# A change to a kernel

A Trainium2 kernel in Tile. Each change is traced through the code before it is run; then its result is given, and at the end why.

## The reference

~~~python
import numpy as np
import jax
import jax.numpy as jnp
def _softmax(x, axis=-1):
    return jax.nn.softmax(x, axis=axis)
def _gelu(x):
    return jax.nn.gelu(x, approximate=True)
def _silu(x):
    return jax.nn.silu(x)
def _sigmoid(x):
    return jax.nn.sigmoid(x)
def _layernorm(x, axis=-1, eps=1e-05):
    m = jnp.mean(x, axis=axis, keepdims=True)
    v = jnp.var(x, axis=axis, keepdims=True)
    return (x - m) / jnp.sqrt(v + eps)
def _scatter_add(tgt, idx, src, axis=0):
    return tgt.at[idx].add(src)
def _segment_sum(src, seg, n):
    return jax.ops.segment_sum(src, seg, n)
kernel_name = 'mk_gnn_preln_d1_gnn_r8_e6f850'
def setup_inputs(seed: int=0):
    np.random.seed(seed)
    _w = jnp.asarray
    def _rec_inputs():
        import jax
        import jax.numpy as jnp
        _gk = jax.random.key(seed)
        x = -0.000202 + 1 * jax.random.normal(jax.random.fold_in(_gk, 1), (12500, 128), jnp.float32)
        _s = jax.random.randint(jax.random.fold_in(_gk, 2), (200000,), 0, 12500, jnp.int32)
        _d = jax.random.randint(jax.random.fold_in(_gk, 3), (200000,), 0, 12500, jnp.int32)
        _loop = jnp.arange(12500, dtype=jnp.int32)
        src = jnp.concatenate([_s, _d, _loop])
        dst = jnp.concatenate([_d, _s, _loop])
        _o = jnp.argsort(dst, stable=True)
        src = src[_o]
        dst = dst[_o]
        edge_attr_20 = -8.62073e-06 + 0.999901 * jax.random.normal(jax.random.fold_in(_gk, 12), (412500, 20), jnp.float32)
        edge_weight = jax.random.uniform(jax.random.fold_in(_gk, 13), (412500,), jnp.float32, 0.0, 0.999999)
        return (x, src, dst, edge_attr_20, edge_weight)
    x, src, dst, edge_attr_20, edge_weight = _rec_inputs()
    def _L0_gnn_setup():
        import jax, jax.numpy as jnp
        import numpy as np
        N_ATOMS = 6250
        N_EDGES = 200000
        N_ATOM_BASIS = 128
        N_RBF = 20
        N_FILTERS = 128
        LOG2 = 0.6931471805599453
        def ssp(x):
            return jax.nn.softplus(x) - LOG2
        key = jax.random.key(seed)
        ks = jax.random.split(key, 16)
        x = jax.random.normal(ks[0], (N_ATOMS, N_ATOM_BASIS), dtype=jnp.float32)
        f_ij = jax.random.normal(ks[1], (N_EDGES, N_RBF), dtype=jnp.float32)
        rcut_ij = jax.random.uniform(ks[2], (N_EDGES,), dtype=jnp.float32)
        idx_i = jnp.sort(jax.random.randint(ks[3], (N_EDGES,), 0, N_ATOMS))
        idx_j = jax.random.randint(ks[4], (N_EDGES,), 0, N_ATOMS)
        s = lambda fi: 1.0 / np.sqrt(fi)
        W_in2f = jax.random.normal(ks[5], (N_ATOM_BASIS, N_FILTERS), dtype=jnp.float32) * s(N_ATOM_BASIS)
        W_f1 = jax.random.normal(ks[6], (N_RBF, N_FILTERS), dtype=jnp.float32) * s(N_RBF)
        b_f1 = jnp.zeros((N_FILTERS,), dtype=jnp.float32)
        W_f2 = jax.random.normal(ks[7], (N_FILTERS, N_FILTERS), dtype=jnp.float32) * s(N_FILTERS)
        b_f2 = jnp.zeros((N_FILTERS,), dtype=jnp.float32)
        W_o1 = jax.random.normal(ks[8], (N_FILTERS, N_ATOM_BASIS), dtype=jnp.float32) * s(N_FILTERS)
        b_o1 = jnp.zeros((N_ATOM_BASIS,), dtype=jnp.float32)
        W_o2 = jax.random.normal(ks[9], (N_ATOM_BASIS, N_ATOM_BASIS), dtype=jnp.float32) * s(N_ATOM_BASIS)
        b_o2 = jnp.zeros((N_ATOM_BASIS,), dtype=jnp.float32)
        return {'x': x, 'f_ij': f_ij, 'rcut_ij': rcut_ij, 'idx_i': idx_i, 'idx_j': idx_j, 'W_in2f': W_in2f, 'W_f1': W_f1, 'b_f1': b_f1, 'W_f2': W_f2, 'b_f2': b_f2, 'W_o1': W_o1, 'b_o1': b_o1, 'W_o2': W_o2, 'b_o2': b_o2}
    _L0_gnn_all = _L0_gnn_setup()
    _L0_gnn_in = {k: v for k, v in _L0_gnn_all.items() if k in ('W_in2f', 'W_f1', 'b_f1', 'W_f2', 'b_f2', 'W_o1', 'b_o1', 'W_o2', 'b_o2')}
    del _L0_gnn_all
    return {'x': x, 'src': src, 'dst': dst, 'edge_attr_20': edge_attr_20, 'edge_weight': edge_weight, 'L0_gnn_W_in2f': _L0_gnn_in['W_in2f'], 'L0_gnn_W_f1': _L0_gnn_in['W_f1'], 'L0_gnn_b_f1': _L0_gnn_in['b_f1'], 'L0_gnn_W_f2': _L0_gnn_in['W_f2'], 'L0_gnn_b_f2': _L0_gnn_in['b_f2'], 'L0_gnn_W_o1': _L0_gnn_in['W_o1'], 'L0_gnn_b_o1': _L0_gnn_in['b_o1'], 'L0_gnn_W_o2': _L0_gnn_in['W_o2'], 'L0_gnn_b_o2': _L0_gnn_in['b_o2']}
def reference(x, src, dst, edge_attr_20, edge_weight, L0_gnn_W_in2f, L0_gnn_W_f1, L0_gnn_b_f1, L0_gnn_W_f2, L0_gnn_b_f2, L0_gnn_W_o1, L0_gnn_b_o1, L0_gnn_W_o2, L0_gnn_b_o2):
    import jax
    import jax.numpy as jnp
    def _L0_gnn_ref(x, f_ij, rcut_ij, idx_i, idx_j, W_in2f, W_f1, b_f1, W_f2, b_f2, W_o1, b_o1, W_o2, b_o2):
        import jax, jax.numpy as jnp
        import numpy as np
        N_ATOMS = 6250
        N_EDGES = 200000
        N_ATOM_BASIS = 128
        N_RBF = 20
        N_FILTERS = 128
        LOG2 = 0.6931471805599453
        def ssp(x):
            return jax.nn.softplus(x) - LOG2
        h = x @ W_in2f
        Wij = ssp(f_ij @ W_f1 + b_f1) @ W_f2 + b_f2
        Wij = Wij * rcut_ij[:, None]
        x_ij = h[idx_j] * Wij
        agg = jax.ops.segment_sum(x_ij, idx_i, num_segments=h.shape[0])
        out = ssp(agg @ W_o1 + b_o1) @ W_o2 + b_o2
        return out
    h = jnp.maximum(_layernorm(x, axis=-1), 0.0)
    x = x + _L0_gnn_ref(h, edge_attr_20, edge_weight, src, dst, L0_gnn_W_in2f, L0_gnn_W_f1, L0_gnn_b_f1, L0_gnn_W_f2, L0_gnn_b_f2, L0_gnn_W_o1, L0_gnn_b_o1, L0_gnn_W_o2, L0_gnn_b_o2)
    return x
~~~

## The kernel

This version passes the check below. Parts that the changes do not touch are left out, as marked.

~~~python
from contextlib import ExitStack
import concourse.bass as bass
import concourse.tile as tile
from concourse import mybir
from concourse.ap import dram_disjoint_views
from concourse.masks import make_identity
from concourse._compat import with_exitstack
F32 = mybir.dt.float32
BF16 = mybir.dt.bfloat16
F16 = mybir.dt.float16
I32 = mybir.dt.int32
AF = mybir.ActivationFunctionType
ALU = mybir.AluOpType
PSUM = bass.MemoryType.PSUM
P = 128
TG = 16
CH = 512
NCHUNK = TG * P // CH
QT = CH // P
SEGS = (88, 40, 30, 14, 14, 8, 8)
XK = 300
RW = P + 1
VIEWS = 16
BG = 8
ZR = 8
ZN = 1
WR = 32
UT = 6
BIG = float(1 << 11)
EPS = 1e-5
FIRST = 64
DIRECT = 6
LONE = 3
NEAR = 2 * P
def ceil_div(a, b):
    return -(-a // b)
# ... lines 37 to 57 left out
):
    nc = tc.nc
    N, D = x.shape
    NG, _, RBF, _ = f_t.shape
    NT = NG * TG
    assert D == P and src_t.shape == (P, NT)
    NTILE = ceil_div(N, P)
    SUMT = ceil_div(N + P, P)
    parts = next(n for n in range(3, SUMT + 1) if SUMT % n == 0)
    const = ctx.enter_context(tc.tile_pool(name="const", bufs=1))
    NBLK = NTILE
    NFLAG = 6 * len(SEGS) + 11
    QB = QT * NBLK
    assert sum(SEGS) == NG
    NCH = ceil_div(n_edges, CH)
    class Segment:
        def __init__(self, k):
            self.g0 = sum(SEGS[:k])
            self.c0 = self.g0 * NCHUNK
            self.c1 = min((self.g0 + SEGS[k]) * NCHUNK, NCH)
            own = [c * CH * N // n_edges for c in (self.c0, self.c1)]
            self.b0 = max(0, own[0] - P // 2) // (P * BG) * BG
# ... lines 80 to 82 left out
            def low(m):
                return max(0, int(m - 5 * m ** 0.5)) // ZR * ZR
            self.low = low(mean)
            self.low_last = low(mean * (N % P or P) / P)
            self.rows = self.row(NBLK)
            self.table = tc.dram_tile([self.rows, RW], F32, name=f"slots{k}")
            self.views = dram_disjoint_views(self.table[:, :], VIEWS + 1)
            self.clears = []
            self.cleared = self.c0 + (self.c1 - self.c0) // 2 if k == 0 else self.c0
        def tiles(self, b):
            return self.T + (self.b0 <= b < self.b1)
        def row(self, b):
            return (b * self.T + min(max(b - self.b0, 0), self.b1 - self.b0)) * P
    def sbuf(name, shape, dtype=F32):
        return const.tile(shape, dtype, name=name)
    def spread(t, n):
        return t[:, None, :].to_broadcast([t.shape[0], n, P])
    QN = QT * P
    NQ = ceil_div(N, QN)
    NC = NG * NCHUNK
    NPART = ceil_div(NC, P)
    WP = 3 * WR
# ... lines 105 to 109 left out
    for c in range(NC):
        n = c * CH * N // n_edges
        table_of.append(0 if n < QN - NEAR - P else min(n // QN, NQ - 1) + 1)
    ident = sbuf("ident", [P, P])
    eps = sbuf("eps", [P, 1])
# ... lines 115 to 122 left out
    before = sbuf("before", [P, P])
# ... lines 124 to 127 left out
    after = sbuf("after", [P, P], F16)
# ... lines 129 to 140 left out
    ln = ctx.enter_context(tc.tile_pool(name="ln", bufs=2))
    state = ctx.enter_context(tc.tile_pool(name="state", bufs=1))
    early_room = state.tile([P, NTILE * P], F32, name="early_room", tag="agg")
# ... lines 144 to 147 left out
    rows_at = NPART * CH * 3 // 2 + CH
    assert DIRECT < NPART
    dst_near = early_room[:, CH:(DIRECT + 1) * CH].bitcast(I32).rearrange("p (k e) -> p k e", e=CH)
    heads = [slice(0, FIRST), slice(FIRST, NC)]
    shifts = [sbuf(f"shift{i}", [1, h.stop - h.start], I32) for i, h in enumerate(heads)]
    def early_row(k):
        return early_room[0:1, rows_at + k * NC:rows_at + (k + 1) * NC]
    first = early_row(0).bitcast(I32)
    base, last_w, strays, kept_in = (early_row(k) for k in range(1, 5))
    def load_x(q):
        n = min(QT, NTILE - q * QT)
        full = min(n, N // P - q * QT)
        xb = ln.tile([P, QT, P], F32, name="xb")
        i0 = int(q == 0)
        if full < n:
            nc.vector.memset(xb[:, full:n, :], 0.0)
            nc.sync.dma_start(xb[:N % P, full, :], x[q * QN + full * P:N, :])
        if full:
            nc.sync.dma_start(xb[:, i0:full, :], x[q * QN + i0 * P:q * QN + full * P, :]
                              .rearrange("(c p) f -> p c f", p=P))
        return xb
    def near_load(a, b):
        nc.sync.dma_start(dst_near[:, a:b, :],
                          dst_c[a:b, :][None, :, :].to_broadcast([P, b - a, CH]))
    def near_check():
        row = dst_near[0:1, :, :].rearrange("p k e -> p (k e)")
        over = early_row(5)[:, 1:2]
        for i, op in enumerate((ALU.max, ALU.min)):
            nc.vector.tensor_reduce(over, row, axis=mybir.AxisListType.X, op=op)
            nc.vector.tensor_scalar(bad[:, NFLAG - 4 - i:NFLAG - 3 - i], over,
                                    float(P - 1) if i == 0 else 0.0, None,
                                    op0=ALU.is_gt if i == 0 else ALU.is_lt)
            yield
    def first_load(i):
        h = heads[i]
        nc.sync.dma_start(first[:, h], dst_c[h, 0:1].rearrange("c o -> o c"))
    def bounds(i, engine):
        h = heads[i]
        c0 = h.start
        while c0 < h.stop:
            t = table_of[c0]
            c1 = next((c for c in range(c0, h.stop) if table_of[c] != t), h.stop)
            engine.memset(base[:, c0:c1], float(tables[t][0]))
            engine.memset(last_w[:, c0:c1], float(tables[t][1] - WR))
            c0 = c1
            yield
    def shift(i):
        h = heads[i]
        nc.vector.tensor_sub(strays[:, h], first[:, h], base[:, h])
        nc.vector.tensor_scalar(kept_in[:, h], strays[:, h], 0.0, None, op0=ALU.max)
        nc.vector.tensor_tensor(kept_in[:, h], kept_in[:, h], last_w[:, h], op=ALU.min)
        nc.vector.tensor_copy(shifts[i], kept_in[:, h])
        nc.vector.tensor_tensor(strays[:, h], strays[:, h], kept_in[:, h], op=ALU.not_equal)
        nc.vector.tensor_reduce(bad[:, NFLAG - 1 - i:NFLAG - i], strays[:, h],
                                axis=mybir.AxisListType.X, op=ALU.max)
    def part_load(k):
        c0, n = parts_c[k]
        nc.sync.dma_start(dc[k][:n, :], dst_c[c0:c0 + n, :])
    def relative(k):
        n = parts_c[k][1]
        d0 = ln.tile([P, 1], F32, name="d0")
        nc.vector.tensor_copy(d0[:n, :], dc[k][:n, 0:1])
        nc.vector.tensor_scalar(rel[:n, k, :], dc[k][:n, :], d0[:n, :], None, op0=ALU.subtract)
    def rel_store(k):
        c0, n = parts_c[k]
        nc.sync.dma_start(rel_d[c0:c0 + n, :], rel[:n, k, :])
    def ranges(psum):
        ends = ln.tile([P, 2, NPART], F32, name="ends", bufs=1)
# ... lines 216 to 224 left out
        worst = ln.tile([P, 1], F32, name="worst_rel", bufs=1)
        nc.vector.tensor_reduce(worst, ends, axis=mybir.AxisListType.XY, op=ALU.max)
        nbad = psum.tile([P, QT, P], F32, name="nbad", tag="acc")[:1, 0, :1]
        nc.tensor.matmul(nbad, worst, ones, start=True, stop=True)
        nc.vector.tensor_copy(bad[:, NFLAG - 3:NFLAG - 2], nbad)
    def constants():
# ... lines 231 to 251 left out
        part_load(0)
        near_load(3, DIRECT)
        make_identity(nc, ident)
        for _ in bounds(0, nc.gpsimd):
# ... lines 256 to 277 left out
        for t in range(QT):
            nc.vector.memset(turn[:, :, t:t + 1], -1.0 if t % 2 else 1.0)
        nc.vector.tensor_scalar(prow_i, prow_i, 7, None, op0=ALU.logical_shift_right)
        nc.vector.tensor_copy(prow, prow_i)
        nc.vector.scalar_tensor_tensor(after, ident, BIG, after, op0=ALU.mult, op1=ALU.add)
        nc.vector.tensor_scalar(rest_of, after, -1.0, 1.0, op0=ALU.mult, op1=ALU.add)
    def biases(psum):
        nc.vector.tensor_scalar(nbf1, bf1, -1.0, None, op0=ALU.mult)
        b12 = psum.tile([P, QT, P], F32, name="b12", tag="v", bufs=3)[:, 0, :]
        nc.tensor.matmul(b12, bf1.to_broadcast([P, P]), wf2, start=True, stop=True)
        nc.vector.tensor_add(bf12, b12, bf2)
    def late_loads():
        nc.sync.dma_start(wo1, w_o1)
        nc.sync.dma_start(wo2, w_o2)
        nc.sync.dma_start(bo1, b_o1[:, None])
        nc.sync.dma_start(bo2, b_o2[None, :].to_broadcast([P, P]))
    def late_biases(psum):
        nc.vector.tensor_scalar(nbo1, bo1, -1.0, None, op0=ALU.mult)
        b12 = psum.tile([P, QT, P], F32, name="b12_out", tag="acc")[:, 0, :]
        nc.tensor.matmul(b12, bo1.to_broadcast([P, P]), wo2, start=True, stop=True)
        nc.vector.tensor_add(bo2, b12, bo2)
    early = {}
    quads = []
    def make_h(q, psum, first=False):
        n = min(QT, NTILE - q * QT)
        i0 = int(q == 0)
        if first:
            i0, n = 0, 1
        xb = x_first if first else early.pop(q, None)
        if xb is None:
            xb = load_x(q)
            for _ in range(3):
                yield
        st = ln.tile([P, QT, 6], F32, name="st")
        mv = ln.tile([P, QT, 2], F32, name="mv")
# ... lines 313 to 315 left out
        rs = ln.tile([P, QT], F32, name="rs")
# ... lines 317 to 319 left out
        ve = ln.tile([P, QT], F32, name="ve")
        nc.vector.tensor_scalar(ve[:, i0:n], mv[:, i0:n, 1], EPS, -0.5, op0=ALU.add, op1=ALU.mult)
        r2 = ln.tile([P, QT], F32, name="r2")
# ... lines 323 to 330 left out
        xps = psum.tile([P, QT, P], F32, name="xps", tag="acc")
        for i in range(i0, n):
            nc.tensor.transpose(xps[:, i, :], xb[:, i, :], ident)
        xT = ln.tile([P, QT, P], F32, name="xT")
        nc.scalar.activation(xT[:, i0:n, :], xps[:, i0:n, :], AF.Relu)
        yield
        hps = psum.tile([P, QT, P], F32, name="hps", tag="acc")
        for i in range(i0, n):
            nc.tensor.matmul(hps[:, i, :], xT[:, i, :], win, start=True, stop=True)
        hb = hb_first if first else ln.tile([P, QT, 3, P], BF16, name="hb")
        nc.scalar.activation(hb[:, i0:n, 0, :], hps[:, i0:n, :], AF.Copy)
        yield
        left = ln.tile([P, QT, P], F32, name="left")
# ... lines 344 to 346 left out
        nc.vector.tensor_sub(hb[:, i0:n, 2, :], left[:, i0:n, :], hb[:, i0:n, 1, :])
        for (b, rows), table in zip(tables, h3_t):
            lo = max(i0, max(0, b - q * QN) // P)
            hi = min(n, (b + rows - q * QN) // P)
            if lo < hi:
                r = q * QN + lo * P - b
                nc.sync.dma_start(
                    table[r:r + (hi - lo) * P, :].rearrange("(c p) f -> p c f", p=P),
                    hb[:, lo:hi, :, :].rearrange("p c k f -> p c (k f)"))
                if b + rows == QN and not first:
                    kept["first"] = True
                    yield
            if q == NQ - 1:
                for r in range(NTILE * P - b, rows, P):
                    if r >= 0:
                        nc.sync.dma_start(table[r:r + P, :], none)
# ... lines 363 to 366 left out
    def softplus_parts(a, r, z, bias):
        nc.scalar.activation(a, z, AF.Abs, bias=bias)
        nc.scalar.activation(r, z, AF.Relu, bias=bias)
    def softplus_end(a, r):
        softplus_logs(a)
        nc.vector.tensor_add(r, r, a)
    def softplus_logs(a):
        nc.scalar.activation(a, a, AF.Exp, scale=-1.0)
        nc.scalar.activation(a, a, AF.Ln, bias=half, scale=0.5)
    def x_pieces(t0, n):
        n0 = t0 * P
        full = min(n, N // P - t0)
        rest = N - n0 - full * P if full < n else 0
        pieces = []
        if full:
            pieces.append((P, slice(0, full), slice(n0, n0 + full * P)))
        if rest:
            pieces.append((rest, slice(full, n), slice(n0 + full * P, N)))
        return pieces
    def x_load(xo, pieces):
        for p, cs, rows in pieces:
            nc.sync.dma_start(xo[:p, cs, :], x[rows, :].rearrange("(c p) f -> p c f", p=p))
    def x_bias(xo, pieces):
        for p, cs, rows in pieces:
            xi = xo[:p, cs, :]
            nc.vector.tensor_add(xi, xi, spread(bo2[:p, :], xi.shape[1]))
    def finish(t0, n, sT, quad, psum, z, xo=None, bank=("v", 3)):
        pieces = x_pieces(t0, n)
        if xo is None:
            xo = quad.tile([P, QT, P], F32, name="xo", bufs=6)
# ... lines 397 to 400 left out
        a_n = quad.tile([P, 2, CH], F32, name="a_out", tag="a", bufs=2)[:, 0, :n * P]
        r_n = quad.tile([P, 2, CH], F32, name="r_out", tag="r", bufs=3)[:, 0, :n * P]
# ... lines 403 to 407 left out
        v = psum.tile([P, QT, P], F32, name="v_out", tag=bank[0], bufs=bank[1])
        for i in range(n):
            nc.tensor.matmul(v[:, i, :], r_n[:, i * P:(i + 1) * P], wo2, start=True, stop=True)
        yield
        for p, cs, rows in pieces:
            xi = xo[:p, cs, :]
            nc.vector.tensor_add(xi, xi, v[:p, cs, :])
        yield
        for p, cs, rows in pieces:
            nc.sync.dma_start(out[rows, :].rearrange("(c p) f -> p c f", p=p), xo[:p, cs, :])
    def anyway(edge, quad, psum):
        none = edge.tile([P, SUMT // parts * P], F32, name="none", bufs=1)
        nc.vector.memset(none, 0.0)
        rows = sums[:, :].rearrange("(p a c) f -> a p (c f)", p=P, a=parts)
        for a in range(parts):
            nc.sync.dma_start(rows[a], none)
        with tc.For_i(0, NG, 1) as g:
            f = edge.tile([P, CH], F32, name="f")
# ... lines 426 to 429 left out
            for name, t in (("src", src_t), ("dst", dst_t)):
                e = edge.tile([P, TG], I32, name=name)
                nc.sync.dma_start(e, t[:, bass.ds(g * TG, TG)])
                ends.append(e)
            rcut = edge.tile([P, TG], F32, name="rcut")
            nc.sync.dma_start(rcut, rcut_t[:, bass.ds(g * TG, TG)])
            src = edge.tile([P, TG], F32, name="src_f")
            nc.vector.tensor_copy(src, ends[0])
            a = edge.tile([P, NCHUNK, CH], F32, name="a")
            r = edge.tile([P, NCHUNK, CH], F32, name="r")
            for c in range(NCHUNK):
                z = psum.tile([P, 2, CH], F32, name="z")[:, 0, :]
# ... lines 442 to 445 left out
            count = edge.tile([P, TG], F32, name="count")
            other = edge.tile([P, TG], F32, name="other")
            row = edge.tile([P, TG], I32, name="row")
            for t in range(TG):
                c, i = divmod(t, QT)
                nodes = psum.tile([P, P], F32, name="nodes")
                nc.tensor.transpose(nodes, src[:, t:t + 1].to_broadcast([P, P]), ident)
                same = quad.tile([P, P], F32, name="same")
                nc.vector.tensor_scalar(same, nodes, src[:, t:t + 1], rcut[:, t:t + 1],
                                        op0=ALU.is_equal, op1=ALU.mult)
                mark = quad.tile([P, P], F32, name="mark")
# ... lines 457 to 465 left out
                near = quad.tile([P, 3, P], BF16, name="near")
# ... lines 467 to 469 left out
                v = psum.tile([P, P], F32, name="v", bufs=3)
                nc.tensor.matmul(v, r[:, c, i * P:(i + 1) * P], wf2, start=True, stop=True)
                hg = quad.tile([P, P], F32, name="hg")
                nc.vector.tensor_add(hg, near[:, 1, :], near[:, 2, :])
                nc.vector.tensor_add(hg, hg, near[:, 0, :])
                m = quad.tile([P, P], F32, name="m")
                nc.vector.tensor_add(m, v, bf2)
                nc.vector.tensor_mul(m, m, hg)
                acc = psum.tile([P, P], F32, name="acc")
                nc.tensor.matmul(acc, same, m, start=True, stop=True)
                o = quad.tile([P, P], F32, name="o")
# ... lines 481 to 484 left out
        for t0 in range(0, NTILE, QT):
            n = min(QT, NTILE - t0)
            o = quad.tile([P, QT, P], F32, name="s_out")
            nc.sync.dma_start(o[:, :n, :], sums[t0 * P:(t0 + n) * P, :].rearrange("(c p) f -> p c f", p=P))
            tps = psum.tile([P, QT, P], F32, name="t_out", tag="nodes")
            for i in range(n):
                nc.tensor.transpose(tps[:, i, :], o[:, i, :], ident)
            sT = quad.tile([P, QT, P], F32, name="sT")
            nc.scalar.activation(sT[:, :n, :], tps[:, :n, :], AF.Copy)
            z = psum.tile([P, 2, CH], F32, name="z_out", tag="z")[:, 0, :]
            for _ in finish(t0, n, sT[:, :n, :].rearrange("p c f -> p (c f)"), quad, psum, z):
                pass
    with tc.tile_pool(name="edge", bufs=2) as edge, tc.tile_pool(
        name="quad", bufs=3
    ) as quad, tc.tile_pool(name="psum", bufs=1, space=PSUM) as psum, tc.tile_pool(name="state_ps", bufs=1, space=PSUM) as state_ps:
        NB = 2
        SB = 8
        kept = {}
        free = state_ps.tile([P, CH], F32, name="free")[:, :QB]
        free_v = free.rearrange("p (t b) -> p t b", b=NBLK)
        count_ps = state_ps.tile([P, P], F32, name="count_ps")
        def clear(seg):
            todo = []
            def put(b, e, low):
                half = seg.tiles(b) * P // 2
                v = seg.views[VIEWS][seg.row(b):seg.row(e), :].rearrange(
                    "(r c) f -> r (c f)", c=half)
                for q in range(0, 2 * (e - b), P):
                    n = min(P, 2 * (e - b) - q)
                    for r in range(low, half - low, ZN * ZR):
                        w = min(ZN * ZR, half - low - r)
                        todo.append((
                            v[q:q + n, r * RW:(r + w) * RW].rearrange("r (k f) -> r k f", f=ZR * RW),
                            zero[:n, None, :].to_broadcast([n, w // ZR, ZR * RW])))
# ... lines 519 to 522 left out
            for b in range(full, NBLK):
                low = seg.low if b < NBLK - 1 else seg.low_last
                half = seg.tiles(b) * P // 2
                n = (half - 2 * low) // ZR
# ... lines 527 to 531 left out
        class Group:
            def __init__(self, g):
                self.g = g
                self.seg = next(s for s in segs if s.g0 * NCHUNK <= g * NCHUNK < s.c1)
                self.n = min(NCHUNK, NCH - g * NCHUNK)
                if g % NB == 0:
                    kept["f"] = edge.tile([P, NB, CH], F32, name="f")
                    for j in range(NCHUNK if g else 0):
                        self.load_f(j)
                self.f = kept["f"][:, g % NB, :]
                i = g - self.seg.g0
                if i % SB == 0:
                    w = min(SB, ceil_div(self.seg.c1, NCHUNK) - g) * TG
                    cols = slice(g * TG, g * TG + w)
                    src_i = edge.tile([P, SB * TG], I32, name="src_i")
                    rcut = edge.tile([P, SB * TG], F32, name="rcut")
# ... lines 548 to 556 left out
                if (g + 1) * NCHUNK > DIRECT:
                    self.rel = edge.tile([WP, NCHUNK, CH], BF16, name="rel", bufs=4)
# ... lines 559 to 563 left out
            def load_f(self, j):
                g = self.g
                nc.sync.dma_start(kept["f"][32 * j:32 * j + RBF, :, :],
                                  f_t[g:g + NB, j].rearrange("b k n -> k b n"))
            def rows(self, c):
                k = self.g * NCHUNK + c
                if k < DIRECT:
                    return
                assert "first" in kept
# ... lines 573 to 575 left out
                self.near[c] = edge.tile([WP, P], BF16, name="near", bufs=8)
# ... lines 577 to 580 left out
            def columns(self):
                if len(self.cols) == 3:
                    w, src_i, _ = self.cols
                    part = edge.tile([P, SB * TG], I32, name="part")
                    nc.vector.tensor_scalar(part[:, :w], src_i[:, :w], 7, None,
                                            op0=ALU.logical_shift_right)
                    blk = edge.tile([P, SB * TG], F32, name="blk")
                    nc.vector.tensor_copy(blk[:, :w], part[:, :w])
                    nc.vector.tensor_scalar(src_i[:, :w], src_i[:, :w], P - 1, None,
                                            op0=ALU.bitwise_and)
                    place = edge.tile([P, SB * TG], F32, name="place")
# ... lines 592 to 595 left out
                    row = edge.tile([P, 2, SB * TG], F32, name="row_of")
# ... lines 597 to 605 left out
                    start = edge.tile([P, SB * TG], F32, name="start")
# ... lines 607 to 617 left out
            def hidden(self, c):
                z = psum.tile([P, 2, CH], F32, name="z")
                for k in range(2):
                    rows = slice(32 * (c + k), 32 * (c + k) + RBF)
                    nc.tensor.matmul(z[:, k, :], wf1[rows, :], self.f[rows, :],
                                     start=True, stop=True)
                self.pair[c] = z
            def hidden_half(self, k):
                if k % 2 == 0:
                    self.z = psum.tile([P, 2, CH], F32, name="z")
                rows = slice(32 * k, 32 * k + RBF)
                nc.tensor.matmul(self.z[:, k % 2, :], wf1[rows, :], self.f[rows, :],
                                 start=True, stop=True)
            def hidden_log(self, c):
                z = self.pair[c]
                a = quad.tile([P, 2, CH], F32, name="a", bufs=2)
                self.pair[c] = z, a
                self.logs(z, a)
            def logs(self, z, a):
                nc.scalar.activation(a, z, AF.Abs, bias=bf1)
                nc.scalar.activation(a, a, AF.Exp, scale=-1.0)
                nc.scalar.activation(a, a, AF.Ln, bias=half, scale=0.5)
            def hidden_end(self, c):
                z, a = self.pair[c]
                r = quad.tile([P, 2, CH], F32, name="r")
                nc.vector.scalar_tensor_tensor(r, z, nbf1, a, op0=ALU.max, op1=ALU.add)
                self.pair[c] = r
            def halves(self, c):
                z = self.z
                a = quad.tile([P, 2, CH], F32, name="a", bufs=2)
                r = quad.tile([P, 2, CH], F32, name="r")
                self.pair[c] = r
                for k in range(2):
                    self.logs(z[:, k, :], a[:, k, :])
                    yield
                    nc.vector.scalar_tensor_tensor(r[:, k, :], z[:, k, :], nbf1, a[:, k, :],
                                                   op0=ALU.max, op1=ALU.add)
                    yield
            def blocks(self, c):
                inb = quad.tile([P, QT, NBLK], F16, name="inb")
                nc.vector.tensor_tensor(
                    inb, count_ps[:, None, :NBLK].to_broadcast([P, QT, NBLK]),
                    self.blk[:, c * QT:(c + 1) * QT, None].to_broadcast([P, QT, NBLK]),
                    op=ALU.is_equal)
                self.inb[c] = inb.rearrange("p t b -> p (t b)")
            def rank(self, c):
                seg = self.seg
                if c == 0:
                    self.top = edge.tile([P, TG], F32, name="top")
                    self.slot = edge.tile([P, TG], I32, name="slot", bufs=4)
# ... lines 668 to 677 left out
            def rank_end(self, c):
# ... lines 679 to 694 left out
                if c == self.n - 1 or self.g < LONE:
                    w = slice(c * QT if self.g < LONE else 0, (c + 1) * QT)
                    top = self.top[:, w]
                    nc.vector.scalar_tensor_tensor(top, top, -BIG,
                                                   turn.rearrange("p c t -> p (c t)")[:, w],
                                                   op0=ALU.add, op1=ALU.mult)
                    nc.vector.tensor_add(top, top, self.start[:, w])
                    nc.vector.tensor_scalar(self.slot[:, w], top, 0.0, float(seg.rows - 1),
                                            op0=ALU.max, op1=ALU.min)
            def pass_on(self):
                nc.tensor.matmul(free, rest_of, kept["inb"], start=False, stop=False,
                                 skip_group_check=True)
            def used(self):
                used = state.tile([1, QT, NBLK], F32, name="used")
                nc.vector.tensor_copy(used.rearrange("p t b -> p (t b)"), free[0:1, :])
                return used
            def limit(self, k, op, bound, used):
                ext = state.tile([1, 1], F32, name="ext")
                nc.vector.tensor_reduce(ext, used, axis=mybir.AxisListType.XY,
                                        op=ALU.max if op == ALU.is_gt else ALU.min)
                nc.vector.tensor_scalar(bad[:, k:k + 1], ext, float(bound), None, op0=op)
            def window(self, c):
                k = self.g * NCHUNK + c
                at = quad.tile([P, CH], BF16, name="at")
                if k < DIRECT:
                    nc.vector.tensor_scalar(at, dst_near[:, k, :], node, None, op0=ALU.is_equal)
                else:
                    at = at[:WP, :]
                    nc.vector.tensor_scalar(at, self.rel[:, c, :], prow[:WP, :], None,
                                            op0=ALU.is_equal)
                self.at_w = at
            def bias(self, c):
                v = psum.tile([P, QT, P], F32, name="v", bufs=3)
                if self.g * NCHUNK + c < 1:
                    nc.tensor.matmul(v.rearrange("p t f -> p (t f)"),
                                     ones[0:1, :].to_broadcast([1, P]), spread(bf12[0:1, :], QT),
                                     start=True, stop=False, skip_group_check=True)
                else:
                    nc.scalar.activation(v, spread(bf12, QT), AF.Copy)
                return v
            def value(self, c, v):
                r = self.pair[c // 2 * 2][:, c % 2, :]
                for i in range(QT):
                    nc.tensor.matmul(v[:, i, :], r[:, i * P:(i + 1) * P], wf2,
                                     start=False, stop=True, skip_group_check=True)
                return v
            def pick(self, c, at, ps):
                if self.g * NCHUNK + c < DIRECT:
                    parts = [hb_first[:, 0, j, :] for j in range(3)]
                else:
                    parts = [self.near.pop(c)]
                for i in range(QT):
                    for j, rows in enumerate(parts):
                        nc.tensor.matmul(ps[:, i, :], at[:, i * P:(i + 1) * P], rows,
                                         start=i == 0 and j == 0,
                                         stop=i == QT - 1 and j == len(parts) - 1,
                                         skip_group_check=True)
            def picked(self, c, ps):
                hg = quad.tile([P, QT, P], F32, name="hg", bufs=2)
                for i in range(QT):
                    j = c * QT + i
                    nc.scalar.activation(hg[:, i, :], ps[:, i, :], AF.Copy,
                                         scale=self.rcut[:, j:j + 1])
                return hg
            def message(self, c, v, hg):
                if c % 2 == 0:
                    kept["o"] = quad.tile([P, 2 * QT, RW], F32, name="o", bufs=4)
# ... lines 762 to 766 left out
                for i in range(QT):
# ... lines 768 to 774 left out
                    if i == 0 and self.g * NCHUNK + c == self.seg.cleared:
                        for name in self.seg.clears:
                            tc.add_manual_dep(
# ... lines 778 to 781 left out
        class Collect:
            def __init__(self, seg):
                self.seg = seg
                self.units = []
                b = 0
                while b < NBLK:
                    T = seg.tiles(b)
                    n = next(n for n in (4, 2, 1) if n == 1 or n * T <= UT and b % n == 0
                             and b + n <= NBLK and seg.tiles(b + n - 1) == T)
                    k = ceil_div(T, UT)
                    cuts = [T * i // k for i in range(k + 1)]
                    self.units += [(b, n, t0, t1 - t0) for t0, t1 in zip(cuts, cuts[1:])]
                    b += n
                self.m, self.to, self.acc, self.done = {}, {}, {}, []
                self.banks = [("acc", 1)]
            def load(self, u):
                if u >= len(self.units):
                    return
                b, nb, t0, nt = self.units[u]
                T, r = self.seg.tiles(b), self.seg.row(b)
                m = edge.tile([P, UT, RW], F32, name="m", bufs=6)
                nc.sync.dma_start(
                    m[:, :nb * nt, :].rearrange("p (b t) f -> p b (t f)", b=nb),
                    self.seg.table[r:r + nb * T * P, :]
                    .rearrange("(b p t) f -> p b t f", p=P, t=T)[:, :, t0:t0 + nt, :]
                    .rearrange("p b t f -> p b (t f)"))
                self.m[u] = m
            def compare(self, u):
                _, nb, _, nt = self.units[u]
                n = nb * nt
                to = edge.tile([P, UT, P], F32, name="to", bufs=3)
                nc.vector.tensor_tensor(to[:, :n, :], count_ps[:, None, :].to_broadcast([P, n, P]),
                                        self.m[u][:, :n, P:].to_broadcast([P, n, P]),
                                        op=ALU.is_equal)
                self.to[u] = to
            def add(self, u):
                b0, nb, t0, nt = self.units[u]
                m, to = self.m.pop(u), self.to.pop(u)
                for j in range(nb * nt):
                    b, t = b0 + j // nt, t0 + j % nt
                    i = b % QT
                    if i == 0 and t == 0:
                        tag, bufs = self.banks[b // QT % len(self.banks)]
                        self.acc[b // QT] = psum.tile([P, QT, P], F32, name="acc", tag=tag,
                                                      bufs=bufs)
                    nc.tensor.matmul(self.acc[b // QT][:, i, :], m[:, j, :P], to[:, j, :],
                                     start=t == 0, stop=t == self.seg.tiles(b) - 1)
                    if t == self.seg.tiles(b) - 1 and (i == QT - 1 or b == NBLK - 1):
                        self.done.append(b)
                        owed.append(self)
            def ends(self, u):
                b0, nb, t0, nt = self.units[u]
                b = b0 + nb - 1
                return t0 + nt == self.seg.tiles(b) and (b % QT == QT - 1 or b == NBLK - 1)
            def keep(self):
                for b in self.done:
                    b0 = b // QT * QT
                    acc = self.acc.pop(b // QT)
                    if "agg" not in kept:
                        kept["agg"] = state.tile([P, NBLK, P], F32, name="agg")
                    sums_b = kept["agg"][:, b0:b + 1, :]
                    if self.seg is segs[0]:
                        nc.scalar.activation(sums_b, acc[:, :b + 1 - b0, :], AF.Copy)
                    else:
                        nc.vector.tensor_add(sums_b, sums_b, acc[:, :b + 1 - b0, :])
                self.done = []
        groups = {}
        NEXT = table_of.index(1) - 1
        LG, LW, LR, LZ = 12, 6, 6, 4
        def of(k):
            return groups[k // NCHUNK], k % NCHUNK
        hgs, ats, vs, bs = {}, {}, {}, {}
        summed = []
        owed = []
        made = {}
        def part(name, upto, make):
            for j in range(made.get(name, -1) + 1, min(upto, NCH - 1) + 1):
                make(*of(j))
                made[name] = j
        def pairs(make):
            return lambda g, c: None if c % 2 else make(g, c)
        def rows(g, c):
            g.rows(c)
        def blocks(g, c):
            if c == 0:
                for _ in g.columns():
                    pass
            g.blocks(c)
        def hidden(g, c):
            g.hidden(c)
        def hidden_log(g, c):
            g.hidden_log(c)
        def hidden_end(g, c):
            g.hidden_end(c)
        def window(g, c):
            g.window(c)
            ats[g.g * NCHUNK + c] = g.at_w
        def group(j):
            if j not in groups and j < NG:
                groups[j] = Group(j)
        def ranks(j):
            if 0 <= j < NCH:
                g, c = of(j)
                g.rank(c)
                yield
                g.rank_end(c)
        tops, ps = [], {}
        def picks(k):
            g, c = of(k)
            ps[k] = psum.tile([P, QT, P], F32, name="picked", tag="v", bufs=3)
            g.pick(c, ats.pop(k), ps[k])
        def step(k, units=()):
            def has(j):
                return 0 <= j < NCH
            group((k + LG) // NCHUNK)
            part("rows", min(k + LW, NEXT if k < NEXT - 2 else NCH) if k > 2 else DIRECT - 1, rows)
            for c, u in units:
                c.load(u + AHEAD)
            if k in vs:
                g, c = of(k)
                g.message(c, vs.pop(k), hgs.pop(k))
            if k == 3:
                part("end", 4, pairs(hidden_end))
            for r in tops:
                for _ in r:
                    pass
            tops.clear()
            for c in owed:
                c.keep()
            owed.clear()
            if has(k + 1):
                g, c = of(k + 1)
                hgs[k + 1] = g.picked(c, ps.pop(k + 1))
                vs[k + 1] = g.value(c, bs.pop(k + 1))
            if has(k + 2):
                picks(k + 2)
                g, c = of(k + 2)
                bs[k + 2] = g.bias(c)
            part("window", k + 3, window)
            part("end", min(k + LZ - 2, made.get("log", -1)), pairs(hidden_end))
            part("blocks", min(k + LR + 1, k + 2 + max(0, k - 3) // 2), blocks)
            for c, u in units:
                c.compare(u)
            upto = max(made["rank"], min(k + LR, k + 2 + max(0, k - 3) // 2))
            ready = [ranks(j) for j in range(made["rank"] + 1, upto + 1)]
            made["rank"] = upto
            for r in ready[:-1]:
                for _ in r:
                    pass
            for r in ready[-1:]:
                next(r, None)
                tops.append(r)
            part("log", min(k + LZ - 1, made["hidden"]), pairs(hidden_log))
            part("hidden", k + LZ, pairs(hidden))
            for c, u in units:
                if summed:
                    summed[0].add(summed[1])
                summed[:] = c, u
        zeros = {}
        units = {}
        collects = [Collect(seg) for seg in segs]
        AHEAD = 3
        clears = [(seg, d) for seg in segs for d in clear(seg)]
        due = [seg.cleared - 20 if seg is segs[0] else seg.c0 - 10 for seg in segs]
        todo = [sum(seg is s for s, _ in clears) for seg in segs]
        t0, i = 0, 0
        while i < len(segs):
            j = max(range(i, len(segs)), key=lambda j: sum(todo[i:j + 1]) / (due[j] - t0))
            n = sum(todo[i:j + 1])
            for m in range(n):
                zeros.setdefault(t0 + m * (due[j] - t0) // n, []).append(clears.pop(0))
            t0, i = due[j], j + 1
        at = [seg.c1 + 9 for seg in segs[:-1]]
        work = [sum(seg.tiles(b) for b in range(NBLK)) for seg in segs[:-1]]
        end = NCH + 6
        rate = {}
        while len(rate) < len(at):
            n = len(at) - len(rate)
            j = max(range(n), key=lambda j: sum(work[j:n]) / (end - at[j]))
            for i in range(j, n):
                rate[i] = sum(work[j:n]) / (end - at[j])
            end = at[j]
        pos = 0.0
        todo = []
        for i, c in enumerate(collects[:-1]):
            for u, (_, nb, _, nt) in enumerate(c.units):
                pos = max(pos, at[i])
                todo.append((int(pos), c, u))
                pos += nb * nt / rate[i]
        i, k = 0, todo[0][0]
        units[k] = [todo[0][1:]]
        while i < len(todo):
            k += 1
            while i < len(todo) and todo[i][0] < k:
                if i + 1 < len(todo):
                    units.setdefault(k, []).append(todo[i + 1][1:])
                else:
                    units.setdefault(k, [])
                i += 1
                if todo[i - 1][1].ends(todo[i - 1][2]):
                    break
        def x_ahead(homes):
            pending = []
            for q, xo in homes:
                n = min(QT, NTILE - q * QT)
                pieces = x_pieces(q * QT, n)
                x_load(xo, pieces)
                xs[q] = xo
                pending.append((xo, pieces))
                yield
                yield
                if len(pending) > 2:
                    x_bias(*pending.pop(0))
            for w in pending:
                yield
                x_bias(*w)
        def as_quad(t):
            return t.rearrange("p (c f) -> p c f", f=P)
        xs = {}
        NX = 14
        def early_homes():
            for q in range(NX):
                if q < 6:
                    yield q, quad.tile([P, QT, P], F32, name="xo", bufs=6)
                elif q < 12:
                    yield q, ln.tile([P, QT, P], F32, name="xo", tag=("xb", "xT", "left")[q // 2 - 3],
                                     bufs=2)
                else:
                    t = ln.tile([P, QT, 3, P], BF16, name="xo", tag="hb", bufs=2)
                    yield q, as_quad(t.rearrange("p c k f -> p (c k f)")[:, :2 * CH].bitcast(F32))
        def late_homes():
            t = None
            for q in range(NX, NQ):
                i = (q - NX) % 2
                if i == 0:
                    if q < NX + 8:
                        t = edge.tile([P, NCHUNK, CH], BF16, name="xr", tag="rel", bufs=4)
                        t = t.rearrange("p c e -> p (c e)").bitcast(F32)
                    else:
                        t = edge.tile([P, NB, CH], F32, name="xf", tag="f")
                        t = t.rearrange("p b e -> p (b e)")
                yield q, as_quad(t[:, i * CH:(i + 1) * CH])
        def rest():
            first_load(1)
            yield from near_check()
            part_load(1)
            late_loads()
            yield from bounds(1, nc.vector)
            shift(1)
            for k in range(1, NPART):
                relative(k)
                if k + 1 < NPART:
                    part_load(k + 1)
                yield
                yield
                rel_store(k)
                for _ in range(4):
                    yield
            yield from ranges(psum)
            late_biases(psum)
        def side():
            others = rest()
            for i in range(1000):
                if i % 9 == 0 and 2 + i // 9 < NQ:
                    quads.append(make_h(2 + i // 9, psum))
                for m in list(quads):
                    if next(m, 1):
                        quads.remove(m)
                if i >= 5 and next(others, 1) and not quads and 2 + i // 9 >= NQ:
                    return
                yield
        with tc.manual_schedule():
            constants()
            nc.scalar.activation(count_ps, places, AF.Copy)
            lone, h0, h1 = make_h(0, psum, True), make_h(0, psum), make_h(1, psum)
            g = groups[0]
            next(lone)
            next(lone)
            biases(psum)
            next(lone)
            part("window", 0, window)
            columns = g.columns()
            next(columns)
            next(lone)
            g.hidden_half(0)
            halves = g.halves(0)
            bs[0] = g.bias(0)
            next(lone)
            g.blocks(0)
            next(halves)
            ready = ranks(0)
            next(ready)
            next(lone)
            picks(0)
            hgs[0] = g.picked(0, ps.pop(0))
            next(halves)
            for _ in columns:
                pass
            next(ready, None)
            vs[0] = g.value(0, bs.pop(0))
            g.hidden_half(1)
            g.message(0, vs.pop(0), hgs.pop(0))
            part("window", 1, window)
            picks(1)
            bs[1] = g.bias(1)
            next(halves)
            g.blocks(1)
            ready = ranks(1)
            next(ready)
            next(halves)
            hgs[1] = g.picked(1, ps.pop(1))
            next(ready, None)
            vs[1] = g.value(1, bs.pop(1))
            g.hidden_half(2)
            part("window", 2, window)
            picks(2)
            g.hidden_half(3)
            halves = g.halves(2)
            next(halves)
            bs[2] = g.bias(2)
            relative(0)
            rel_store(0)
            early[1] = load_x(1)
            group(1)
            group(2)
            g.message(1, vs.pop(1), hgs.pop(1))
            g.blocks(2)
            ready = ranks(2)
            next(ready)
            next(halves)
            hgs[2] = g.picked(2, ps.pop(2))
            next(halves)
            vs[2] = g.value(2, bs.pop(2))
            next(ready, None)
            part("window", 3, window)
            picks(3)
            bs[3] = g.bias(3)
            next(halves)
            made.update(rank=2, blocks=2, hidden=3, end=3, log=3, rows=DIRECT - 1)
            part("hidden", 4, pairs(hidden))
            part("window", 4, window)
            g.message(2, vs.pop(2), hgs.pop(2))
            for _ in range(4):
                next(h0)
            aside = side()
            x_early, x_late = x_ahead(early_homes()), x_ahead(late_homes())
            assert all(k > 1 for k in units)
            for k in range(2, max(NCH, max(units) + 1)):
                for seg, d in sum((zeros.get(j, []) for j in range(0 if k == 2 else k, k + 1)), []):
                    seg.clears.append(nc.sync.dma_start(*d).ins.name)
                now = units.get(k, ())
                for c, u in now:
                    if u == 0:
                        for i in range(AHEAD):
                            c.load(i)
                step(k, now)
                if k == 2:
                    shift(0)
                for _ in range(2):
                    next(h0, None)
                for _ in range((0, 0, 1, 1, 2, 2)[k] if k < 6 else 1):
                    next(h1, None)
                if k > NEXT - 3:
                    next(aside, None)
                if k >= XK:
                    next(x_early, None)
                if k >= NCH - 2:
                    next(x_late, None)
            summed[0].add(summed[1])
            for c in owed:
                c.keep()
            owed.clear()
            worst = state.tile([1, 1], F32, name="worst")
            nc.vector.tensor_reduce(worst, bad, axis=mybir.AxisListType.X, op=ALU.max)
            nc.vector.tensor_copy(flag, worst)
            for _ in x_early:
                pass
            for _ in x_late:
                pass
            last = collects[-1]
            last.banks = [("acc", 1), ("v", 3)]
            z = psum.tile([P, 2, CH], F32, name="z_out", tag="z")
            outs = []
            for q in range(NQ):
                n = min(QT, NTILE - q * QT)
                sT = kept["agg"][:, q * QT:q * QT + n, :].rearrange("p c f -> p (c f)")
                outs.append(finish(q * QT, n, sT, quad, psum, z[:, q % 2, :], xs[q]))
            def stages(q):
                for d in (1, 2, 3, 4, 5):
                    if 0 <= q - d < NQ:
                        next(outs[q - d], None)
            for u in range(5):
                last.load(u)
            last.compare(0)
            last.compare(1)
            q = 0
            for u in range(len(last.units)):
                last.load(u + 5)
                if u + 2 < len(last.units):
                    last.compare(u + 2)
                done = last.done
                last.done = []
                last.add(u)
                if done:
                    now, last.done = last.done, done
                    last.keep()
                    last.done = now
                    stages(q)
                    q += 1
            last.keep()
            owed.clear()
            for q in range(q, NQ + 5):
                stages(q)
    missed = nc.values_load(flag[0:1, 0:1], min_val=0, max_val=P)
    with tc.If(missed > 0):
        with tc.tile_pool(name="any_e", bufs=2) as edge, tc.tile_pool(
            name="any_q", bufs=2
        ) as quad, tc.tile_pool(name="any_ps", bufs=1, space=PSUM) as psum:
            anyway(edge, quad, psum)
_WEIGHTS = ["W_in2f", "W_f1", "b_f1", "W_f2", "b_f2", "W_o1", "b_o1", "W_o2", "b_o2"]
def kernel(**inputs):
    import numpy as np
    import concourse.bacc as bacc
    from concourse.bass_utils import run_bass_kernel_spmd
    x = np.ascontiguousarray(inputs["x"])
    edge_attr = np.asarray(inputs["edge_attr_20"])
    n_edges, n_rbf = edge_attr.shape
    size = TG * P
    pad = -n_edges % size
    def padded(a, spread=0):
        more = np.arange(pad, dtype=a.dtype) * spread % x.shape[0]
        return np.concatenate([np.asarray(a), more.astype(a.dtype)])
    def by_partition(a):
        return np.ascontiguousarray(a.reshape(-1, P).T)
    dst = np.pad(np.asarray(inputs["dst"]), (0, pad), mode="edge")
    f_t = np.pad(edge_attr, ((0, pad), (0, 0)))
    f_t = f_t.reshape(-1, NCHUNK, CH, n_rbf).transpose(0, 1, 3, 2)
    arrays = {
        "x": x,
        "src_t": by_partition(padded(inputs["src"], P)),
        "dst_t": by_partition(dst),
        "dst_c": dst.reshape(-1, CH),
        "rcut_t": by_partition(padded(inputs["edge_weight"])),
        "f_t": np.ascontiguousarray(f_t),
    }
    for name in _WEIGHTS:
        arrays[name] = np.ascontiguousarray(inputs[f"L0_gnn_{name}"])
    nc = bacc.Bacc("TRN2", target_bir_lowering=False, num_devices=1)
    args = [
        nc.dram_tensor(f"in_{k}", a.shape, mybir.dt.from_np(a.dtype), kind="ExternalInput").ap()
        for k, a in arrays.items()
    ]
    args.append(nc.dram_tensor("out_0", x.shape, F32, kind="ExternalOutput").ap())
    with tile.TileContext(nc) as tc:
        gnn_kernel(tc, *args, n_edges)
    r = run_bass_kernel_spmd(nc, [{f"in_{k}": a for k, a in arrays.items()}], core_ids=[0])
    return r.results[0]["out_0"]
~~~

## The check

Each version is built for the chip and then run in the instruction-level simulator with its race detector on. The run must end, and the outputs must be finite and agree with the reference within bounds. A version can fail by a data race, a semaphore race, a deadlock, NaN or inf, wrong values, a read of memory that it has not written, or a refusal by the build. The simulator fills memory that was never written with NaN and refuses most reads of bytes that still belong to an earlier tile. Tile gives a tile its slot at its first write; tiles of one tag take their slots in the order in which the code first writes them, while other ready work may be reordered; a deadlock over slots is found when the kernel is built. The race detector takes semaphore waits and drains, with what follows from them, as order. Queue order serves between TensorE's matmuls and transposes, except in the row-tile case below; on another engine it does not order a compute instruction's write after an earlier compute instruction's read, whatever the distance. It also counts as data races, when nothing orders them, two engines on one PSUM bank and 32-partition quadrant, reads included; two matmuls from different row tiles of one tiling mode into one bank and quadrant; and two Pool instructions in which different Q7 cores both read or both write the same 16 partitions, the cores being counted from each operand's start partition. A wait on an engine's compute instruction covers its earlier compute instructions. Most reads of SBUF or PSUM bytes last written under another tensor's name are refused, padding included.

## Change 1, to the kernel above

~~~diff
--- before.py
+++ after.py
@@ -894,7 +894,7 @@
             def has(j):
                 return 0 <= j < NCH
             group((k + LG) // NCHUNK)
-            part("rows", min(k + LW, NEXT if k < NEXT - 2 else NCH) if k > 2 else DIRECT - 1, rows)
+            part("rows", min(k + LW, NEXT if k < NEXT - 1 else NCH) if k > 3 else DIRECT - 1, rows)
             for c, u in units:
                 c.load(u + AHEAD)
             if k in vs:
@@ -1135,12 +1135,14 @@
                         for i in range(AHEAD):
                             c.load(i)
                 step(k, now)
-                if k == 2:
+                if k == 3:
                     shift(0)
-                for _ in range(2):
+                    next(h0)
+                    next(h0)
+                for _ in range((0, 0, 0, 1, 1, 2, 2)[k] if k < 7 else 1):
+                    next(h1, None)
+                if k == 5:
                     next(h0, None)
-                for _ in range((0, 0, 1, 1, 2, 2)[k] if k < 6 else 1):
-                    next(h1, None)
                 if k > NEXT - 3:
                     next(aside, None)
                 if k >= XK:
~~~

### Trace

1. Hunks in order.
- `rows` gate: `k > 2` becomes `k > 3`, and `NEXT - 2` becomes `NEXT - 1`. It touches the `near` tiles (tag bufs=8) and the table reads.
- Main loop: `shift(0)` and two `next(h0)` move from k=2 to k=3. The `h1` tuple moves one step later. `h0` gets one last advance at k=5, where it used to get two every step. This touches `shifts[0]`, `bad`, PSUM tag `acc` (one slot), ln tags `hb`, `left` and `xT`, and the DRAM tables.

2. NEXT by hand. `n = c*512*12500//412500`, about 15.515c, against the threshold `QN - NEAR - P` = 128. c=8 gives 124 (table 0) and c=9 gives 139 (table 1). Hence `table_of.index(1)` = 9 and NEXT = 8.

3. Rows trips. `made["rows"]` is 5.
- k=2, 3: upto 5, nothing.
- k=4: min(10, 8) = 8, so rows 6, 7, 8.
- k=5, 6: upto 8, nothing.
- k=7: `k < 7` is false, so upto 13: rows 9 to 13.
- k=8: row 14, and one per step from there.

Does a pick come before its `near`? `picks(k + 2)` takes chunk 6 at k=4, after the rows part of the same step. Chunk 9 is taken at k=7, after rows 9. `self.near.pop(c)` therefore always finds its key. At k=7 the live ones are 9 to 13, five of eight slots.

4. Is `kept["first"]` set by k=4? `h0` has had 4 advances before the loop and receives 2 at k=3, six in all. The old version also reached six before its rows at k=3, where the assert applied, so six reach the flag. All of k=3 precedes step 4, and the table 0 store is emitted before that flag.

5. Can the bare `next(h0)` raise? `lone` takes six bare advances through the same generator without the `kept` yield, so it has at least six yields. `h0` adds that one. Unless an omitted yield is reserved for `first`, the sixth advance of `h0` still yields.

6. Table 1 for rows 9 to 13 (nodes 139 to 201) needs both h0 and h1. After the `first` yield, the seventh advance of `h0` at k=5 goes on through `for (b, rows), table in zip(tables, h3_t)` and stores into table 1; no later table ends at QN, so no second yield of that kind stops it. `h1` advances 0, 1, 1, 2, 2 at k=2..6: six by the end of k=6. Formerly six by the end of k=5 with rows 9 at k=6. Both stores again precede the reads in program order, so Tile records the read after write. Lines 363-366 of `make_h` are left out; anything after a trailing yield there would be dropped for `h0`.

7. `shift(0)` at the end of k=3 writes `shifts[0]`, whose first readers are rows 6 at k=4. Its inputs `first`, `base` and `last_w` for head 0 are set up early, and `first_load(1)` waits for i >= 5 in `side`, about k=11. The heads also occupy separate columns.

8. Does `window(6)` at k=3 now run before something that `rows(6)` provides? It reads `self.rel`, allocated in `Group.__init__`. The load lies in lines 559-563 or in the omitted parts of `rows`. Printed order puts `rel_store(0)` just before `group(1)`, which fits a load at construction. If it were per chunk in `rows`, the window would read unwritten bytes. This stays the one open point; the printed lines do not show such a load.

9. Slots. Tag `acc`, one slot: h0's `hps` from before the loop (its `left` follows at k=3), h1's `xps` and its `hps` at k=5, then quad 2 from `side`, which starts at k=6 and yields three times after its load. The tenancies are sequential and each reader is emitted before the next writer, so no cycle. `hb`: h0's slot is read by the store at k=5, h1 takes the other, quad 2 later reuses the first. `xb`: h0 and `early[1]` hold the two; `load_x(2)` at k=6 takes h0's, whose last read was the transpose.

10. Queues. The table 1 store of h1 now sits on the sync queue at k=6 and waits for vector work of the same step; that work depends on matmuls emitted earlier, not on a later sync DMA. The read at k=4 waits for h0's store from k=3, and the picks on TensorE wait behind h0's own already issued matmuls. No loop appears.

11. Weighing: every producer and consumer moved by the same one step. The riskiest new access is rows 9 of table 1 at k=7, closed by `if k == 5: next(h0, None)` and the six h1 advances through k=6. Remaining doubt: the unseen `rel` load and the unseen tail of `make_h`. A pass is forecast.

Verdict before the run: it passes the check (chance of passing: 86 in 100).

### Result

The version passed the check. It also gave the right result on a Trainium2 chip.

## Why change 1 passed

A near version produced NaN or inf:

~~~text
NonfiniteError: h3_1_92 has 12288 nan elements, 100%
~~~

From that version to this one:

~~~diff
--- before.py
+++ after.py
@@ -1142,5 +1142,5 @@
                 for _ in range((0, 0, 0, 1, 1, 2, 2)[k] if k < 7 else 1):
                     next(h1, None)
-                if k == 7:
+                if k == 5:
                     next(h0, None)
                 if k > NEXT - 3:
~~~

The weakest place is the handover of table 1. By the code, NEXT is 8, so the new gate holds rows at chunk 8 until step 7. There `NEXT if k < NEXT - 1 else NCH` first lets chunks 9 to 13 read table 1.

Quad 0's part of that table, from tile 1 on (`i0 = int(q == 0)`), is stored by `h0` after the `kept["first"] = True` yield. With six advances done by the end of k=3, the seventh comes from `if k == 5: next(h0, None)`. It runs after step 5 and two steps before the first read, so Tile sees a write followed by a read.

The near version placed this advance at `k == 7`. It runs after `step(k, now)`, so the rows of step 7 were emitted before the store. Its message names `h3_1_92`, likely table 1, with 12288 NaN elements, 100%. That is 32 * 3 * 128: one window of WR rows with three parts of P, none of them written.

The deciding rule has two halves. By the check, memory never written is NaN; and Tile takes dependencies from the accesses already issued, so a read issued before its write in program order does not wait for it. That six advances reach the flag cannot be counted from the printed lines, since parts of `make_h` are left out; the pass bears it out, because `assert "first" in kept` holds at k=4. The chip also gave the right result.

The trace in hindsight. The forecast was right. Step 6 decided it, with the rows trips of step 3.

Step 11 is false: "every producer and consumer moved by the same one step". `h0`'s seventh advance went from k=3 to k=5, two steps. Rows 9 to 12 went from k=6 to k=7, and row 13 stayed at k=7.

Step 6 is false in "needs both h0 and h1": windows of 32 rows near estimates 139 to 201 stay below QN = 512, in quad 0.

Steps 5, 6, 8 and 9 rested on left-out lines: the yields of `make_h`, the table list, the `rel` load and the placing of `hps`. The pass settles that the bare advances do not raise, that window 6 reads written bytes, and that no needed store of `h0` lay beyond its seventh advance.

To carry over. When a change delays generator advances that emit stores, count the advances up to each store and compare with the step that first issues a read of that table, including whether the advance runs before or after that step's reads.
